# A change to a kernel

A Trainium2 kernel in Tile for eight cores. Each change is traced through the code before it is run; then its result is given, and at the end why.

## The inputs

From the reference program:

~~~python
kernel_name = 'mk_seq_postln_d1_jaxref_r4_386a6e'
_drawn_inputs = setup_float32
def setup_float32(seed: int=0):
    np.random.seed(seed)
    _w = jnp.asarray
    def _L0_attn_setup():
        import jax, jax.numpy as jnp
        import numpy as np
        B, N, D = (2, 1024, 512)
        H, DH, W = (8, 128, 128)
        SCALE = 8.0
        def _l2norm(t):
            return t / jnp.maximum(jnp.linalg.norm(t, axis=-1, keepdims=True), 1e-12)
        key = jax.random.key(0)
        ks = jax.random.split(key, 5)
        return {'x': jax.random.normal(ks[0], (B, N, D), jnp.float32), 'Wq': jax.random.normal(ks[1], (H * DH, D), jnp.float32) * 0.02, 'Wkv': jax.random.normal(ks[2], (2 * H * DH, D), jnp.float32) * 0.02, 'q_scale': jnp.ones((DH,), jnp.float32), 'k_scale': jnp.ones((DH,), jnp.float32), 'Wg': jax.random.normal(ks[3], (H, D), jnp.float32) * 0.02, 'bg': jnp.zeros((H,), jnp.float32), 'Wo': jax.random.normal(ks[4], (D, H * DH), jnp.float32) * 0.02}
    _L0_attn_in = _L0_attn_setup()
    def _L0_ffn_setup():
        import jax, jax.numpy as jnp
        import numpy as np
        B, S, DIM = (2, 512, 512)
        INTER = 256
        E = 8
        K = 2
        N_SHARED = 1
        ROUTE_SCALE = 1.0
        key = jax.random.key(0)
        ks = jax.random.split(key, 8)
        s_in = 1.0 / np.sqrt(DIM)
        s_hid = 1.0 / np.sqrt(INTER)
        return {'x': jax.random.normal(ks[0], (B, S, DIM), dtype=jnp.float32), 'gate_w': jax.random.normal(ks[1], (E, DIM), dtype=jnp.float32) * s_in, 'w1': jax.random.normal(ks[2], (E, INTER, DIM), dtype=jnp.float32) * s_in, 'w2': jax.random.normal(ks[3], (E, DIM, INTER), dtype=jnp.float32) * s_hid, 'w3': jax.random.normal(ks[4], (E, INTER, DIM), dtype=jnp.float32) * s_in, 'ws1': jax.random.normal(ks[5], (N_SHARED * INTER, DIM), dtype=jnp.float32) * s_in, 'ws2': jax.random.normal(ks[6], (DIM, N_SHARED * INTER), dtype=jnp.float32) * s_hid, 'ws3': jax.random.normal(ks[7], (N_SHARED * INTER, DIM), dtype=jnp.float32) * s_in}
    _L0_ffn_in = _L0_ffn_setup()
    _d = {'L0_attn_x': _L0_attn_in['x'], 'L0_attn_Wq': _L0_attn_in['Wq'], 'L0_attn_Wkv': _L0_attn_in['Wkv'], 'L0_attn_q_scale': _L0_attn_in['q_scale'], 'L0_attn_k_scale': _L0_attn_in['k_scale'], 'L0_attn_Wg': _L0_attn_in['Wg'], 'L0_attn_bg': _L0_attn_in['bg'], 'L0_attn_Wo': _L0_attn_in['Wo'], 'L0_ffn_gate_w': _L0_ffn_in['gate_w'], 'L0_ffn_w1': _L0_ffn_in['w1'], 'L0_ffn_w2': _L0_ffn_in['w2'], 'L0_ffn_w3': _L0_ffn_in['w3'], 'L0_ffn_ws1': _L0_ffn_in['ws1'], 'L0_ffn_ws2': _L0_ffn_in['ws2'], 'L0_ffn_ws3': _L0_ffn_in['ws3']}
    _x0 = _d['L0_attn_x']
    _d['L0_attn_x'] = jax.random.normal(jax.random.fold_in(jax.random.key(0), 1), (4, 1024, 512), dtype=_x0.dtype)
    del _x0
    return _d
def setup_float32(seed=0):
    import zlib
    import numpy as np
    out = dict(_drawn_inputs(seed))
    spreads = {'L0_attn_q_scale': (1.0, 0.6), 'L0_attn_k_scale': (1.0, 0.6), 'L0_attn_bg': (0.0, 0.8)}
    factors = {'L0_attn_Wq': 2.705, 'L0_attn_Wg': 5.837}
    for name, (base, spread) in spreads.items():
        noise = np.random.default_rng([zlib.crc32(name.encode()), seed]).standard_normal(out[name].shape)
        drawn = base * np.exp(spread * noise) if base else spread * noise
        out[name] = jnp.asarray(drawn.astype(out[name].dtype))
    for name, factor in factors.items():
        out[name] = (out[name] * factor).astype(out[name].dtype)
    return out
def setup_inputs():
    return {k: jnp.asarray(v).astype(jnp.bfloat16) for k, v in setup_float32(0).items()}
~~~

## The kernel

This version passes the check below.

~~~python
import ml_dtypes
import numpy as np
import concourse.bass as bass
from concourse import mybir
from concourse.libnrt import (
    PhysicalAddress,
    get_dma_mask_from_physical,
    logical_to_physical_core_id,
)
ALL8 = ("core_a", "core_b", "hbm")
ACTF = mybir.ActivationFunctionType
ALU = mybir.AluOpType
BF = mybir.dt.bfloat16
F32 = mybir.dt.float32
AX = mybir.AxisListType
GROUPS = [list(range(8))]
P = 128
D = 512
KC = 4
H = 4
NB = 8
NEG = 1.0e30
LN_EPS = 1e-5
WC = 3968
def input_shard_spec():
    return {
        "L0_attn_x": (("core_a", "core_b"), None, None),
        "L0_attn_Wq": ("hbm", None),
        "L0_ffn_w1": (ALL8, None, None),
        "L0_ffn_w2": (ALL8, None, None),
        "L0_ffn_w3": (ALL8, None, None),
        "L0_attn_Wg": ("hbm", None),
        "L0_attn_bg": ("hbm",),
    }
def _phys(arm, rank):
    logical = arm.logical - arm.logical % 8 + rank
    return logical_to_physical_core_id(logical, arm.node_id_4, trn_type="TRN2")
def _alike():
    for lg in range(128):
        if logical_to_physical_core_id(
            lg, 0, trn_type="TRN2"
        ) != logical_to_physical_core_id(lg, 1, trn_type="TRN2"):
            return False
    return True
def _consts():
    c = np.zeros((P, 128 + 256 * 2 + 8 * 128), np.float32)
    c[:, 0:128] = np.eye(P)
    q = np.arange(P)[:, None]
    k = np.arange(P)[None, :]
    prev = np.where(k >= q, 0.0, NEG)
    cur = np.where(k <= q, 0.0, NEG)
    c[:, 128:256] = NEG
    c[:, 256:384] = cur
    c[:, 384:512] = prev
    c[:, 512:640] = cur
    for e in range(8):
        c[e, 640 + e * 128 : 640 + (e + 1) * 128] = 1.0
    return c.astype(ml_dtypes.bfloat16)
def _n_eng(src, dst):
    return bin(get_dma_mask_from_physical(src, dst)).count("1")
def kernel(tc, ins, outs):
    nc = tc.nc
    out = outs[0]
    x = ins["L0_attn_x"]
    Wq, Wkv, Wo = ins["L0_attn_Wq"], ins["L0_attn_Wkv"], ins["L0_attn_Wo"]
    n_arms = 128 if _alike() else 512
    cdram = nc.inline_tensor(_consts(), name="consts")
    POOL = [mybir.EngineType.Pool]
    pid = nc.sync.partition_id()
    hh = nc.sync.snap(pid % 2)
    b128 = nc.sync.snap(pid // 2) * 128
    def send(cc, arm, dst_ap, src_ap, rank, sem):
        dst = _phys(arm, rank)
        pa = PhysicalAddress.from_phys(dst, node_id=arm.node_id_4)
        cc.remote_dma(
            dst_ap,
            src_ap,
            remote_sem=sem,
            pid=pa.pnc,
            routing_id=pa.rid,
            dma_engine_mask=get_dma_mask_from_physical(arm.pa.phys, dst),
        )
    with (
        tc.sbuf_pool(name="keep", bufs=1) as keep,
        tc.sbuf_pool(name="wk", bufs=2) as wk,
        tc.sbuf_pool(name="mk", bufs=4) as mk,
        tc.sbuf_pool(name="sm", bufs=4) as sm,
        tc.psum_pool(name="ptr", bufs=2) as ptr,
        tc.psum_pool(name="psim", bufs=2) as psim,
        tc.psum_pool(name="ph", bufs=2) as ph,
        tc.psum_pool(name="py", bufs=2) as py,
    ):
        cst = keep.tile([P, 128 + 512 + 1024], BF, name="cst")
        ident = cst[:, 0:128]
        wk_nat = keep.tile([P, H, D], BF, name="wk_nat", tag="n1")
        wq_nat = keep.tile([P, H, D], BF, name="wq_nat", tag="n2")
        wv_nat = keep.tile([P, H, D], BF, name="wv_nat", tag="n3")
        x_own = keep.tile([P, 4, D], BF, name="x_own")
        x_peer = keep.tile([P, 4, D], BF, name="x_peer", tag="n4")
        mask04 = keep.tile([P, 2, 256], BF, name="mask04")
        w13_nat = keep.tile([P, 4, D], BF, name="w13_nat", tag="w13")
        w2_nat = keep.tile([P, 4, 256], BF, name="w2_nat")
        wo_nat = keep.tile([P, 4, 128], BF, name="wo_nat")
        s_nat = keep.tile([P, 3, 128], BF, name="s_nat")
        gg_nat = keep.tile([P, 2, D], BF, name="gg_nat")
        bg_row = keep.tile([P, H], BF, name="bg_row")
        qks = keep.tile([P, 2], BF, name="qks")
        all_w = keep.tile([P, 8, WC], BF, name="all_w")
        mine_w = keep.tile([P, WC], BF, name="mine_w", tag="mw")
        woT = keep.tile([P, 8, 512], BF, name="woT")
        wkT = keep.tile([P, H, KC, 128], BF, name="wkT", tag="wkT")
        wqT = keep.tile([P, H, KC, 128], BF, name="wqT", tag="wqT")
        wvT = keep.tile([P, H, KC, 128], BF, name="wvT", tag="wvT")
        c1 = keep.tile([P, 4, 4096], BF, name="c1", tag="c1")
        xT = c1[:, 0, :].rearrange("p (s c t) -> p s c t", s=2, c=KC)
        kT = c1[:, 1, :].rearrange("p (h t) -> p h t", h=H)
        qT = c1[:, 2, :].rearrange("p (h t) -> p h t", h=H)
        v = c1[:, 3, :].rearrange("p (j t) -> p j t", j=NB)
        oT = keep.tile([P, NB, H, 128], BF, name="oT")
        recv_o = keep.tile([P, 4, H, 128], BF, name="recv_o")
        x1b = keep.tile([P, 4, D], BF, name="x1b")
        x1T = keep.tile([P, 4, KC, 128], BF, name="x1T")
        def rows(ap):
            return ap.rearrange("(t p) c -> p t c", p=P)
        nc.scalar.dma_start(cst[:, 0:128], cdram[:, 0:128])
        nc.sync.dma_start(wk_nat[:], rows(Wkv[bass.ds(hh * 512, 512), :]))
        nc.sync.dma_start(x_own[:], rows(x[0, bass.ds(hh * 512, 512), :]))
        nc.scalar.dma_start(qks[:, 0:1], ins["L0_attn_q_scale"][:].unsqueeze(1))
        nc.scalar.dma_start(qks[:, 1:2], ins["L0_attn_k_scale"][:].unsqueeze(1))
        nc.sync.dma_start(x_peer[:], rows(x[0, bass.ds((1 - hh) * 512, 512), :]))
        nc.sync.dma_start(w2_nat[:], rows(ins["L0_ffn_w2"][0, :, :]))
        nc.sync.dma_start(
            s_nat[:, 0, :], ins["L0_ffn_ws1"][bass.ds(hh * 128, 128), bass.ds(b128, 128)]
        )
        nc.sync.dma_start(
            s_nat[:, 1, :], ins["L0_ffn_ws3"][bass.ds(hh * 128, 128), bass.ds(b128, 128)]
        )
        nc.sync.dma_start(
            s_nat[:, 2, :], ins["L0_ffn_ws2"][bass.ds(b128, 128), bass.ds(hh * 128, 128)]
        )
        nc.sync.dma_start(wo_nat[:], rows(Wo[:, bass.ds(pid * 128, 128)]))
        nc.sync.dma_start(w13_nat[:, 0:2, :], rows(ins["L0_ffn_w1"][0, :, :]))
        nc.sync.dma_start(w13_nat[:, 2:4, :], rows(ins["L0_ffn_w3"][0, :, :]))
        nc.sync.dma_start(wq_nat[:], rows(Wq[:, :]))
        nc.sync.dma_start(wv_nat[:], rows(Wkv[bass.ds(hh * 512 + 1024, 512), :]))
        nc.gpsimd.memset(gg_nat[:], 0.0)
        nc.gpsimd.memset(bg_row[:], 0.0)
        nc.sync.dma_start(gg_nat[0:H, 0, :], ins["L0_attn_Wg"][:, :])
        nc.sync.dma_start(gg_nat[0:8, 1, :], ins["L0_ffn_gate_w"][:, :])
        nc.sync.dma_start(bg_row[0:1, :], ins["L0_attn_bg"][:].unsqueeze(0))
        nc.sync.dma_start(cst[:, 128:], cdram[:, 128:])
        cd = cdram[:, 128:640].rearrange("p (m c) -> p m c", m=2)
        nc.sync.dma_start(mask04[:, 0:1, :], cd[:, bass.ds(1 - hh, 1), :])
        nc.sync.dma_start(mask04[:, 1:2, :], cd[:, bass.ds(hh, 1), :])
        nc.scalar.preload_act_table_set("abs_reciprocal_sqrt_and_small")
        onesb = keep.tile([P, P], BF, name="onesb")
        nc.vector.memset(onesb[:], 1.0)
        half_c = keep.tile([P, 16], F32, name="half_c")
        nc.gpsimd.memset(half_c[:], -0.5)
        comb = keep.tile([P, 4, 128], BF, name="comb")
        nc.gpsimd.memset(comb[:], 0.0)
        qks_s = keep.tile([P, 1], F32, name="qks_s")
        nc.vector.scalar_tensor_tensor(
            qks_s[:], qks[:, 0:1], -1.0, qks[:, 1:2], ALU.mult, ALU.mult
        )
        flip = [0]
        def evac(dst, src):
            flip[0] += 1
            if flip[0] % 5 in (1, 3):
                nc.vector.tensor_copy(dst, src)
            else:
                nc.scalar.copy(dst, src)
        def transposes(pairs, dst, where=None):
            if where:
                t = where([P, 8, 128], "btr", BF)
            else:
                t = ptr.tile([P, 8, 128], BF, name="tr", tag="tr")
            for i, sp in enumerate(pairs):
                nc.tensor.transpose(t[:, i, :], sp, ident)
            evac(dst, t[:, 0 : len(pairs), :])
        def blk(ap, c):
            return ap[:, c * 128 : (c + 1) * 128]
        def w_transposes(nat, dst):
            for h in range(0, H, 2):
                transposes(
                    [blk(nat[:, h + i, :], c) for i in range(2) for c in range(KC)],
                    dst[:, h : h + 2, :, :].rearrange("p h c t -> p (h c) t"),
                )
        w_transposes(wk_nat, wkT)
        for s, xs in ((1, x_own), (0, x_peer)):
            for j in range(0, 4, 2):
                transposes(
                    [blk(xs[:, j + jj, :], c) for c in range(KC) for jj in range(2)],
                    xT[:, s, :, j * 128 : (j + 2) * 128],
                )
        rq8 = keep.tile([P, H, NB], F32, name="rq8")
        for s in (1, 0):
            sl = slice(s * 512, (s + 1) * 512)
            for h in range(H):
                kp = py.tile([P, 512], F32, name="y")
                for c in range(KC):
                    nc.tensor.matmul(
                        kp[:],
                        wkT[:, h, c, :],
                        xT[:, s, c, :],
                        start=c == 0,
                        stop=c == KC - 1,
                    )
                sq = wk.tile([P, 512], BF, name="sq")
                nc.scalar.square(sq[:], kp[:])
                sp = psim.tile([P, 512], F32, name="sim")
                nc.tensor.matmul(sp[:], onesb[:], sq[:], start=True, stop=True)
                rk = wk.tile([P, 512], F32, name="rk")
                nc.scalar.activation(rk[:], sp[:], ACTF.Abs_reciprocal_sqrt)
                nc.vector.scalar_tensor_tensor(
                    kT[:, h, sl], rk[:], 1e12, kp[:], ALU.min, ALU.mult
                )
                nc.vector.tensor_scalar(
                    kT[:, h, sl], kT[:, h, sl], qks_s[:], None, ALU.mult
                )
        for i, off in ((0, 0), (2, 256)):
            transposes(
                [
                    blk(w13_nat[:, i + ii, :], c)
                    for c in range(KC)
                    for ii in range(2)
                ],
                mine_w[:, 0:2048].rearrange("p (c w) -> p c w", c=KC)[
                    :, :, off : off + 256
                ],
            )
        transposes(
            [blk(w2_nat[:, t, :], m) for m in range(2) for t in range(4)],
            mine_w[:, 2048:3072].rearrange("p (i t) -> p i t", i=8),
        )
        transposes(
            [s_nat[:, i, :] for i in range(3)] + [wo_nat[:, t, :] for t in range(4)],
            mine_w[:, 3072:3968].rearrange("p (i t) -> p i t", i=7),
        )
        with tc.collective(
            replica_groups=GROUPS, shared_outs=[all_w[:]], sems=1, stream="w"
        ) as cc:
            inc = cc.remote_dma_broadcast_einops(
                all_w[:], mine_w[:], remote_sem=cc.sems[0], repeat="R p f -> S p R f"
            )
            inc = inc if isinstance(inc, int) else 16
            cc.wait_inc(cc.sems[0], inc, acquire=[all_w[:]])
        w_transposes(wq_nat, wqT)
        def q_half(s):
            sl = slice(s * 512, (s + 1) * 512)
            rqp = py.tile([P, H, 4], F32, name="rqp", tag="y")
            for h in range(H):
                qp = ph.tile([P, 512], F32, name="h")
                for c in range(KC):
                    nc.tensor.matmul(
                        qp[:],
                        wqT[:, h, c, :],
                        xT[:, s, c, :],
                        start=c == 0,
                        stop=c == KC - 1,
                    )
                evac(qT[:, h, sl], qp[:])
                sq = wk.tile([P, 512], BF, name="sq")
                nc.scalar.square(sq[:], qT[:, h, sl])
                for jj in range(4):
                    nc.tensor.matmul(
                        rqp[:, h, jj : jj + 1],
                        blk(sq[:], jj),
                        onesb[:, 0:1],
                        start=True,
                        stop=True,
                    )
                rq = rq8[:, h, s * 4 : (s + 1) * 4]
                nc.vector.tensor_scalar(
                    rq, rqp[:, h, :], 1e-24, 1.0 / 64.0, ALU.max, ALU.mult
                )
                nc.gpsimd.tensor_tensor(rq, rq, half_c[:, 0:4], ALU.pow)
        wgT2 = keep.tile([P, 8, 128], BF, name="wgT2")
        transposes(
            [blk(gg_nat[:, i, :], c) for i in range(2) for c in range(KC)], wgT2[:]
        )
        gp = py.tile([P, NB, H], F32, name="gp", tag="y")
        for j in range(NB):
            s, jj = j // 4, j % 4
            for c in range(KC):
                nc.tensor.matmul(
                    gp[:, j, :],
                    blk(xT[:, s, c, :], jj),
                    wgT2[:, c, 0:H],
                    start=c == 0,
                    stop=False,
                )
            nc.tensor.matmul(gp[:, j, :], onesb[:], bg_row[:], start=False, stop=True)
        gd = keep.tile([P, NB, H], F32, name="gd")
        zero = keep.tile([P, 1], F32, name="zero")
        nc.vector.tensor_scalar(zero[:], rk[:, 0:1], 1e12, 0.0, ALU.min, ALU.mult)
        nc.scalar.activation(gd[:], gp[:], ACTF.Exp, scale=-1.0, bias=zero[:])
        nc.vector.tensor_scalar(gd[:], gd[:], 1.0, None, ALU.add)
        def v_block(j):
            s, jj = j // 4, j % 4
            vp = ph.tile([P, 512], F32, name="h")
            for c in range(KC):
                nc.tensor.matmul(
                    vp[:],
                    blk(xT[:, s, c, :], jj),
                    wvT[:, :, c, :],
                    start=c == 0,
                    stop=c == KC - 1,
                )
            evac(v[:, j, :], vp[:])
        q_half(0)
        w_transposes(wv_nat, wvT)
        v_block(7)
        v_block(0)
        nc.sync.dma_start(
            woT[:, 0:4, :], all_w[:, bass.ds(hh * 4, 4), 3456:3968]
        )
        nc.sync.dma_start(
            woT[:, 4:8, :], all_w[:, bass.ds((1 - hh) * 4, 4), 3456:3968]
        )
        def attend(j):
            jp = (j - 1) % NB
            sl = slice(j * 128, (j + 1) * 128)
            if j == 0:
                m = mask04[:, 0, :]
            elif j == 4:
                m = mask04[:, 1, :]
            else:
                m = cst[:, 384:640]
            pt = wk.tile([P, H, 256], BF, name="p")
            rs = sm.tile([P, H], F32, name="rs")
            nm = sm.tile([P, H], F32, name="nm")
            for hp in range(2):
                s = psim.tile([P, 2, 256], F32, name="sim")
                for i in range(2):
                    h = hp * 2 + i
                    if j == 0:
                        for half, ks in ((0, slice(896, 1024)), (1, slice(0, 128))):
                            nc.tensor.matmul(
                                s[:, i, half * 128 : half * 128 + 128],
                                qT[:, h, sl],
                                kT[:, h, ks],
                                start=True,
                                stop=True,
                            )
                    else:
                        nc.tensor.matmul(
                            s[:, i, :],
                            qT[:, h, sl],
                            kT[:, h, jp * 128 : (j + 1) * 128],
                            start=True,
                            stop=True,
                        )
                neg = wk.tile([P, 2, 256], F32, name="neg", tag="rk")
                for i in range(2):
                    h = hp * 2 + i
                    nc.vector.tensor_tensor_reduce(
                        out=neg[:, i, :],
                        in0=s[:, i, :],
                        in1=m,
                        scale=rq8[:, h, j : j + 1],
                        scalar=3.0e38,
                        op0=ALU.add,
                        op1=ALU.min,
                        accum_out=nm[:, h : h + 1],
                    )
                    nc.scalar.activation(
                        pt[:, h, :],
                        neg[:, i, :],
                        ACTF.Exp,
                        scale=-1.0,
                        bias=nm[:, h : h + 1],
                        accum_out=rs[:, h : h + 1],
                    )
            nc.vector.tensor_tensor(rs[:], rs[:], gd[:, j, :], ALU.mult)
            nc.vector.reciprocal(rs[:], rs[:])
            for h in range(H):
                nc.vector.tensor_scalar(
                    pt[:, h, :], pt[:, h, :], rs[:, h : h + 1], None, ALU.mult
                )
            pT = wk.tile([P, H * 2, 128], BF, name="pT")
            transposes(
                [blk(pt[:, h, :], i) for h in range(H) for i in range(2)], pT[:]
            )
            op = ptr.tile([P, H, 128], F32, name="op", tag="tr")
            for h in range(H):
                for i, jj in enumerate((jp, j)):
                    nc.tensor.matmul(
                        op[:, h, :],
                        blk(v[:, jj, :], h),
                        pT[:, h * 2 + i, :],
                        start=i == 0,
                        stop=i == 1,
                    )
            evac(oT[:, j, :, :], op[:])
        mine_y = keep.tile([P, 4, D], BF, name="mine_y", tag="n4")
        combT = keep.tile([P, 4, 128], BF, name="combT")
        def ln(dst, pre):
            st = sm.tile([P, 6], F32, name="st")
            nc.vector.bn_stats(st[:], pre)
            mv = sm.tile([P, 2], F32, name="mv")
            nc.vector.bn_aggr(mv[:], st[:])
            r = sm.tile([P, 1], F32, name="r")
            nc.gpsimd.tensor_scalar(r[:], mv[:, 1:2], LN_EPS, None, ALU.add)
            nc.gpsimd.tensor_tensor(r[:], r[:], half_c[:, 0:1], ALU.pow)
            nc.vector.tensor_scalar(
                dst, pre, mv[:, 0:1], r[:], ALU.subtract, ALU.mult
            )
        rot = [[(ph, "h")], 0]
        def bank(shape, name, dtype=F32):
            pool, tag = rot[0][rot[1] % len(rot[0])]
            rot[1] += 1
            return pool.tile(shape, dtype, name=name, tag=tag)
        def wo_ln(t):
            yp = bank([P, 512], "yp")
            for c in range(8):
                lhsT = oT[:, 4 + t, c, :] if c < 4 else recv_o[:, t, c - 4, :]
                nc.tensor.matmul(yp[:], lhsT, woT[:, c, :], start=c == 0, stop=c == 7)
            pre = wk.tile([P, D], F32, name="pre")
            nc.vector.tensor_tensor(pre[:], yp[:], x_own[:, t, :], ALU.add)
            ln(x1b[:, t, :], pre[:])
        def x1_transpose(t):
            transposes([blk(x1b[:, t, :], c) for c in range(KC)], x1T[:, t], bank)
        def gating(t):
            lp = bank([P, 8], "lp")
            for c in range(KC):
                nc.tensor.matmul(
                    lp[:],
                    x1T[:, t, c, :],
                    wgT2[:, 4 + c, 0:8],
                    start=c == 0,
                    stop=c == KC - 1,
                )
            lg = sm.tile([P, 8], F32, name="lg")
            nc.vector.tensor_copy(lg[:], lp[:])
            m8 = sm.tile([P, 8], F32, name="m8")
            nc.vector.max(m8[:], lg[:])
            nm = sm.tile([P, 1], F32, name="nm1")
            nc.vector.tensor_scalar(nm[:], m8[:, 0:1], -1.0, None, ALU.mult)
            ex = sm.tile([P, 8], F32, name="ex")
            ss = sm.tile([P, 1], F32, name="ss")
            nc.scalar.activation(ex[:], lg[:], ACTF.Exp, bias=nm[:], accum_out=ss[:])
            nc.vector.reciprocal(ss[:], ss[:])
            sel = sm.tile([P, 8], F32, name="sel")
            nc.vector.tensor_scalar(
                sel[:], lg[:], m8[:, 1:2], ss[:], ALU.is_ge, ALU.mult
            )
            nc.vector.scalar_tensor_tensor(
                comb[:, t, 0:8], sel[:], 0.5, ex[:], ALU.mult, ALU.mult
            )
        wBs = [
            keep.tile([P, 2, 8, 128], BF, name=f"wB{i}", tag=("wvT", "wqT")[i])
            for i in range(2)
        ]
        def comb_stage(t):
            transposes([comb[:, t, :]], combT[:, t, :], bank)
            wB = wBs[t // 2][:, t % 2]
            for e in range(0, 8, 4):
                wb = bank([P, 4, 128], "wb")
                for i in range(4):
                    nc.tensor.matmul(
                        wb[:, i, :],
                        cst[:, 640 + (e + i) * 128 : 640 + (e + i + 1) * 128],
                        combT[:, t, :],
                        start=True,
                        stop=True,
                    )
                nc.scalar.copy(wB[:, e : e + 4, :], wb[:])
        ys = {}
        def expert(t, e):
            if e is None:
                ys[t] = py.tile([P, 512], F32, name="y")
            g = mk.tile([P, 2, 128], BF, name="g")
            hx = bank([P, 2, 2, 128], "hx")
            for k in range(2):
                for m in range(2):
                    for c in range(KC):
                        if e is None:
                            w = all_w[:, 2 * c + m, 3072 + k * 128 : 3200 + k * 128]
                        else:
                            o = c * 512 + k * 256 + m * 128
                            w = all_w[:, e, o : o + 128]
                        nc.tensor.matmul(
                            hx[:, k, m, :],
                            w,
                            x1T[:, t, c, :],
                            start=c == 0,
                            stop=c == KC - 1,
                        )
            th = mk.tile([P, 2, 128], F32, name="th")
            nc.scalar.activation(th[:], hx[:, 0], ACTF.Tanh, scale=0.5)
            nc.vector.scalar_tensor_tensor(
                th[:], th[:], 1.0, hx[:, 0], ALU.add, ALU.mult
            )
            if e is None:
                nc.vector.scalar_tensor_tensor(
                    g[:], th[:], 0.5, hx[:, 1], ALU.mult, ALU.mult
                )
            else:
                nc.vector.tensor_tensor(g[:], th[:], hx[:, 1], ALU.mult)
                wB = wBs[t // 2][:, t % 2, e : e + 1, :]
                nc.gpsimd.tensor_tensor(
                    g[:], g[:], wB.to_broadcast([P, 2, 128]), ALU.mult
                )
            for m in range(2):
                if e is None:
                    w = all_w[:, m : 8 : 2, 3328:3456]
                else:
                    w = all_w[:, e, 2048 + m * 512 : 2048 + (m + 1) * 512]
                nc.tensor.matmul(
                    ys[t][:],
                    g[:, m, :],
                    w,
                    start=e is None and m == 0,
                    stop=e == 7 and m == 1,
                )
        def experts(t, *es):
            for e in es:
                expert(t, e)
        def finish(t):
            pre = wk.tile([P, D], F32, name="pre")
            nc.vector.tensor_tensor(pre[:], ys[t][:], x1b[:, t, :], ALU.add)
            ln(mine_y[:, t, :], pre[:])
        with tc.collective(
            replica_groups=GROUPS, shared_outs=[recv_o[:]], sems=4, stream="o"
        ) as cc:
            def swap(i):
                sl = slice(i, i + 1)
                for arm in tc.SwitchCoreId(POOL, n=n_arms):
                    rank = arm.logical % 8
                    send(cc, arm, recv_o[:, sl], oT[:, sl], rank ^ 1, cc.sems[i])
                    cc.wait_inc(
                        cc.sems[i],
                        _n_eng(_phys(arm, rank ^ 1), arm.pa.phys),
                        acquire=[recv_o[:, sl]],
                    )
            attend(0)
            q_half(1)
            v_block(3)
            v_block(4)
            attend(4)
            swap(0)
            v_block(1)
            v_block(5)
            attend(1)
            wo_ln(0)
            attend(5)
            x1_transpose(0)
            expert(0, None)
            gating(0)
            v_block(2)
            v_block(6)
            comb_stage(0)
            swap(1)
            attend(2)
            experts(0, 0)
            attend(6)
            experts(0, 1, 2)
            wo_ln(1)
            experts(0, 3)
            x1_transpose(1)
            swap(2)
            attend(3)
            experts(0, 4)
            gating(1)
            attend(7)
            experts(0, 5, 6)
            comb_stage(1)
            swap(3)
        every = keep.tile([P, 8, 4, D], BF, name="every", tag="c1")
        ov = out[:, :, :].rearrange("b (h t p) d -> p t (b h) d", h=2, p=P)
        with tc.collective(
            replica_groups=GROUPS, shared_outs=[every[:]], sems=4, stream="y"
        ) as cc:
            def ship(t):
                for arm in tc.SwitchCoreId(POOL, n=n_arms):
                    rank = arm.logical % 8
                    if rank:
                        send(
                            cc, arm, every[:, rank, t], mine_y[:, t], 0, cc.sems[t]
                        )
                    else:
                        if t == 0:
                            cc.wait_entry_barrier(synchronizes=[every[:]])
                        cc.wait_inc(
                            cc.sems[t],
                            sum(_n_eng(_phys(arm, r), arm.pa.phys) for r in range(1, 8)),
                            acquire=[every[:, 1:8, t]],
                        )
                with tc.If(pid == 0):
                    nc.sync.dma_start(out=ov[:, t, 0, :], in_=mine_y[:, t, :])
                    nc.sync.dma_start(out=ov[:, t, 1:8, :], in_=every[:, 1:8, t, :])
            experts(0, 7)
            finish(0)
            rot[0] = [(ph, "h"), (psim, "sim"), (ptr, "tr")]
            for t in range(1, 4):
                experts(t, None, 0, 1)
                if t < 3:
                    wo_ln(t + 1)
                experts(t, 2)
                ship(t - 1)
                experts(t, 3)
                if t < 3:
                    x1_transpose(t + 1)
                experts(t, 4)
                if t < 3:
                    gating(t + 1)
                experts(t, 5, 6)
                if t < 3:
                    comb_stage(t + 1)
                experts(t, 7)
                finish(t)
            ship(3)
~~~

## The check

Each version is built for the chip and then run in the instruction-level simulator with its race detector on. The run must end, and the outputs must be finite and agree with the reference within bounds. A version can fail by a data race, a semaphore race, a deadlock, NaN or inf, wrong values, a read of memory that it has not written, or a refusal by the build. The simulator fills memory that was never written with NaN and refuses most reads of bytes that still belong to an earlier tile. Tile gives a tile its slot at its first write; tiles of one tag take their slots in the order in which the code first writes them, while other ready work may be reordered; a deadlock over slots is found when the kernel is built.

## Change 1, to the kernel above

~~~diff
--- before.py
+++ after.py
@@ -533,6 +533,7 @@
                         cc.sems[i],
                         _n_eng(_phys(arm, rank ^ 1), arm.pa.phys),
                         acquire=[recv_o[:, sl]],
+                        expected_ns=2500,
                     )
             attend(0)
             q_half(1)
@@ -541,30 +542,31 @@
             attend(4)
             swap(0)
             v_block(1)
-            v_block(5)
             attend(1)
             wo_ln(0)
-            attend(5)
             x1_transpose(0)
             expert(0, None)
             gating(0)
+            comb_stage(0)
+            v_block(5)
+            attend(5)
+            experts(0, 0)
             v_block(2)
             v_block(6)
-            comb_stage(0)
             swap(1)
+            experts(0, 1)
             attend(2)
-            experts(0, 0)
+            experts(0, 2)
+            wo_ln(1)
             attend(6)
-            experts(0, 1, 2)
-            wo_ln(1)
-            experts(0, 3)
+            experts(0, 3, 4)
             x1_transpose(1)
             swap(2)
+            experts(0, 5)
             attend(3)
-            experts(0, 4)
             gating(1)
+            experts(0, 6)
             attend(7)
-            experts(0, 5, 6)
             comb_stage(1)
             swap(3)
         every = keep.tile([P, 8, 4, D], BF, name="every", tag="c1")
~~~

### Trace

1. Hunk by hunk.
 - Hunk 1 adds `expected_ns=2500` to the `cc.wait_inc` in `swap`. Semaphores `cc.sems[0..3]`, counts and the acquire of `recv_o[:, sl]` keep their text.
 - Hunk 2 reorders calls. `v_block(5)` and `attend(5)` move below `gating(0)`; `comb_stage(0)` moves above `v_block(5)`, `v_block(2)` and `v_block(6)`; the `experts(0, ...)` calls spread out; `wo_ln(1)` moves ahead of `attend(6)`. Touched: `v`, `oT`, `recv_o`, `wBs[0]` (keep, tag `wvT`), `ph` tag `h`, `ptr` tag `tr`, `psim` tag `sim`, and `py`.

2. `expected_ns=2500`: does it move a count? The increment is still `_n_eng(...)` and each swap has its own semaphore, so no printed wait value changes. Whether the builder accepts the keyword is not printed; it reads as a timing hint.

3. Does each `attend(j)` find its `v` blocks?
 - Each reads `v[:, jp]` and `v[:, j]`. `attend(1)` wants 0 and 1: `v_block(0)` is early and `v_block(1)` is just above.
 - `attend(5)` wants 4 and 5: both precede it.
 - `attend(2)` wants 1 and 2, `attend(6)` wants 5 and 6, `attend(3)` wants 2 and 3, `attend(7)` wants 6 and 7. All are written earlier in the text.

4. Does `wo_ln(t)` find its inputs? `wo_ln(0)` reads `oT[:, 4]` and `recv_o[:, 0]`, after `attend(4)` and `swap(0)`. `wo_ln(1)` reads `oT[:, 5]` and `recv_o[:, 1]`; `attend(5)` and `swap(1)` both stand above it. `swap(1)` sends `oT[:, 1]`, written by `attend(1)`. Data order holds.

5. Does the expert order hold? For t=0 the sequence is None, 0, 1, 2, 3, 4, 5, 6, then 7. `start` falls on None with m=0 and `stop` on e=7 with m=1. `experts(0, 0)` reads `wBs[0][:, 0]`, written by `comb_stage(0)`, which is now earlier. `py` has two slots: `ys[0]` holds one, and `q_half(1)`, the last `rqp` user, precedes it.

6. Slot of `wBs[0]`. The tile is `keep.tile([P, 2, 8, 128], BF, ..., tag=("wvT", "wqT")[i])`, and `keep` has `bufs=1`. Thus `wBs[0]` shares its only slot with `wvT`. Its first write is `nc.scalar.copy(wB[:, e : e + 4, :], wb[:])` in `comb_stage(0)`. That copy must follow the release of `wvT`, which depends on every reader of `wvT`.

7. Who reads `wvT`? Each `v_block` uses `wvT[:, :, c, :]` as the moving operand. In the earlier text `v_block(6)` was the last, directly before `comb_stage(0)`. Now `v_block(5)`, `v_block(2)` and `v_block(6)` come after `comb_stage(0)`. So the copy into `wBs[0]` waits for three later blocks.

8. Could those blocks simply run ahead, as ready work?
 - `v_block` takes `vp = ph.tile([P, 512], F32, name="h")`, from `ph` with two slots.
 - At this point `rot[0]` is `[(ph, "h")]`, so `bank` also draws only from `ph` tag `h`. `comb_stage(0)` takes, in order, `btr`, `wb` for e=0 and `wb` for e=4.
 - `btr` frees after its evacuation into `combT`, which needs nothing from `wvT`. Then `wb`(0) and `wb`(4) are written by matmuls and occupy both slots.
 - Each `wb` is released only after its `scalar.copy` into `wB`.
 - Tiles of a tag are first written in code order, so `vp` of `v_block(5)` stands behind both `wb` tiles and cannot overtake them.

9. The cycle: `vp` of `v_block(5)` needs a `ph` slot; both are held by `wb` until the copies; the copies need the `wvT` slot; that slot needs `v_block(5)`, `v_block(2)` and `v_block(6)`. No member can go first. Even after a hypothetical `v_block(5)`, two more readers remain.

10. Could another slot break it? The `ptr` and `psim` banks join `rot[0]` only after `finish(0)`, far below. `wBs[1]` uses `wqT`, whose last reader is `q_half(1)`, already above its first write in `comb_stage(2)`; that one closes.

11. Weighing: data order of `v`, `oT`, `recv_o` and `ys[0]` holds. The slot cycle of steps 6 to 9 does not depend on timing and would be met while the scheduler allocates slots at build, ahead of any simulated value. The forecast is a deadlock over slots.

Verdict before the run: it deadlocks (chance of passing: 4 in 100).

### Result

The version deadlocked.

~~~text
concourse.bass_interp.DeadlockException: Deadlock detected!
Tile every_5442 (needed by I-5444, InstRemoteDMABroadcastHostgenTriggerAnt from kernel.py::574) is waiting for a slot of tag 'c1' of pool 'keep' (bufs=1); all of that tag's slots are held by c1_140.
Tile tr_3141 (needed by I-3142, InstMatmult from kernel.py::179) is waiting for a slot of tag 'tr' (without tag= or offset=, a tile's tag is its name) of pool 'ptr' (bufs=2); all of that tag's slots are held by op_1928, op_3061.
Tile p_4356 (needed by I-4364, InstActivation from kernel.py::367) is waiting for a slot of tag 'p' (without tag= or offset=, a tile's tag is its name) of pool 'wk' (bufs=2); all of that tag's slots are held by p_3115, p_4267.
Tile wB0_556 (needed by I-1879, InstTensorCopy from kernel.py::468) is waiting for a slot of tag 'wvT' of pool 'keep' (bufs=1); all of that tag's slots are held by wvT_139.
Tile h_1886 (needed by I-1887, InstMatmult from kernel.py::303) is waiting for a slot of tag 'h' (without tag= or offset=, a tile's tag is its name) of pool 'ph' (bufs=2); all of that tag's slots are held by wb_1874, wb_1880.
If the tiles on a line above must be live at the same time, raise bufs= for their tag or give some of them another tag.
Core 0, ins I-1888, InstMatmult from kernel.py::303 deadlocked waiting for instruction I-1887, InstMatmult from kernel.py::303 to start in instruction I-1888
Core 0, ins I-1889, InstMatmult from kernel.py::303 deadlocked waiting for instruction I-1888, InstMatmult from kernel.py::303 to start in instruction I-1889
Core 0, ins I-1891, InstTensorCopy from kernel.py::172 deadlocked waiting for instruction I-1890, InstMatmult from kernel.py::303 to complete in instruction I-1891
Core 0, ins I-1930, InstMatmult from kernel.py::388 deadlocked waiting for instruction I-1891, InstTensorCopy from kernel.py::172 to complete in instruction I-1930
[cut]
~~~

## Trying a fix

Step 9 found it: `wB0_556` waits for `wvT_139`, while `h_1886`, the `vp` of `v_block(5)`, finds both `ph` slots held by `wb_1874` and `wb_1880`. All three later `v_block` calls must precede `comb_stage(0)`; `wBs[1]` needs no such move.

~~~diff
--- before.py
+++ after.py
@@ -548,10 +548,10 @@
             expert(0, None)
             gating(0)
+            v_block(5)
+            v_block(2)
+            v_block(6)
             comb_stage(0)
-            v_block(5)
             attend(5)
             experts(0, 0)
-            v_block(2)
-            v_block(6)
             swap(1)
             experts(0, 1)
~~~

Every reader of `wvT` now stands above the first write of `wBs[0]`, and each `vp` is evacuated before the `wb` tiles need its `ph` slot. The three blocks write parts of `v` that no earlier `attend` reads. No count and no space total changes. The remaining risk is a second fault behind the first, in the new order of swaps and experts; their data order holds, so a pass is likely. Chance of passing: 93 in 100.

The patched version passed the check.

The run confirms that the order without the cycle passes; the patched version was not run on a chip. The patch cures the fault and keeps `expected_ns=2500` and the other moves. It gives up `comb_stage(0)` ahead of the three blocks. The try's "must precede" is too strong: it holds only while `wBs[0]` keeps tag `wvT` and the `vp` tiles of the blocks stand behind the `wb` tiles for the slots of `ph`. No run tested `expected_ns` alone.

## Why change 1 failed

The rule that decides is that a tile takes its slot at its first write, and that tiles of one tag are first written in code order; both are stated with the check. With `bufs=1`, the new tile waits for every reader of the old one. Three of those readers stood behind the two `wb` tiles for a slot of `ph`, and each `wb` is freed only by its copy into the new tile. In the first kernel, `comb_stage(0)` stood after all eight `v_block` calls, so no reader was left behind the copy.

On a chip. The build stops while the instructions are being ordered, so no program exists and nothing reaches a chip.

The trace in hindsight. The forecast was right, and by the real cause: steps 6 to 9 decided it.

Step 10 rightly leaves `wBs[1]` alone: `comb_stage(t)` indexes `wBs[t // 2][:, t % 2]`, so t=2 is its first use, and `q_half(1)` precedes it. Step 5 speaks only of the order in the text, and there `comb_stage(0)` does stand before `experts(0, 0)`; that the tile never receives its slot is the matter of steps 6 to 9.

Step 2 left the `expected_ns` keyword open; the patched version keeps it and passes, which settles that it is accepted.

To carry over. When calls are reordered, check for each tile that reuses another tile's single slot by tag whether a reader of the old tile now comes after the new tile's first write. If one does, check whether it can still run first: it cannot when it needs a slot that is freed only after that write.
